# A change to a kernel

A Trainium2 kernel in raw Bass. Each change is traced through the code before it is run; then its result is given, and at the end why.

## The inputs

From the reference program:

~~~python
kernel_name = 'mk_conv_seq_d2_conv_nhwc256_r2_77eefb'
~~~

The reference program's inputs, by name, type and shape:

~~~text
x: float32 [2, 128, 128, 128]
L0_conv_n1_g: float32 [128]
L0_conv_n1_b: float32 [128]
L0_conv_n2_g: float32 [128]
L0_conv_n2_b: float32 [128]
L0_conv_w1: float32 [2, 8, 16, 16]
L0_conv_b1: float32 [2, 8, 16]
L0_conv_w2: float32 [2, 8, 16, 16]
L0_conv_b2: float32 [2, 8, 16]
L0_conv_mw1: float32 [128, 512]
L0_conv_mb1: float32 [512]
L0_conv_mw2: float32 [512, 128]
L0_conv_mb2: float32 [128]
L1_conv_n1_g: float32 [128]
L1_conv_n1_b: float32 [128]
L1_conv_n2_g: float32 [128]
L1_conv_n2_b: float32 [128]
L1_conv_w1: float32 [2, 8, 16, 16]
L1_conv_b1: float32 [2, 8, 16]
L1_conv_w2: float32 [2, 8, 16, 16]
L1_conv_b2: float32 [2, 8, 16]
L1_conv_mw1: float32 [128, 512]
L1_conv_mb1: float32 [512]
L1_conv_mw2: float32 [512, 128]
L1_conv_mb2: float32 [128]
~~~

## The kernel

This version passes the check below. Parts that the changes do not touch are left out, as marked.

~~~python
from contextlib import ExitStack
import numpy as np
import concourse.bass as bass
from concourse import mybir
F32 = mybir.dt.float32
F32R = mybir.dt.float32r
I32 = mybir.dt.int32
ALU = mybir.AluOpType
ACT = mybir.ActivationFunctionType
P = 128
IMAGES, LAYERS = 2, 2
H = W = C = 128
# ... lines 13 to 18 left out
ROWS = 4
TILES = H // ROWS
# ... lines 21 to 23 left out
BATCHES = KWS // GROUP
UNITS = 2 * BATCHES + 2
# ... lines 26 to 31 left out
LAG = 2
PAIRS = TILES // 2
RS = PAIRS + 1
Z_POOL = TILES - 2
BATCH = (2, 4, 4, 5, 5, 5, 4, 3)
# ... lines 37 to 43 left out
R_DVE = 20
# ... lines 45 to 48 left out
R_POOL0 = TILES - R_DVE
# ... lines 50 to 60 left out
def dft_constants():
# ... lines 62 to 64 left out
    scale = 1 / np.sqrt(P)
    k = np.arange(EVEN, dtype=np.float64)
    cos = np.cos(turn * np.outer(n, k)) * scale
    sin = np.sin(turn * np.outer(n, k)) * scale
    fw = np.stack([cos[:, :KWS], -sin[:, :KWS]], 2)
    fw[:, 0, 1] = cos[:, KWS]
    fh = np.concatenate([np.cos(turn * np.outer(h, k)), np.sin(turn * np.outer(h, k[1:-1]))], 1) * scale
    k_of = np.concatenate([k, -k[1:-1]])
    ih = np.concatenate([np.cos(turn * np.outer(k_of, h[:HALF + 1])),
                         np.sin(turn * np.outer(k_of, -h[HALF + 1:]))], 1) * scale
# ... lines 75 to 84 left out
class Chain:
# ... lines 86 to 93 left out
    def enter(self, trip, per, first):
        self.base, self.n, self.trip, self.per = self.base + self.n - first * per, 0, trip, per
# ... lines 96 to 98 left out
def afno(nc, x, consts, params, out):
    ctx = ExitStack()
    with ctx:
# ... lines 102 to 113 left out
        first = sb("first", [P, H, C])
# ... lines 115 to 135 left out
        FW, FH, IH, DE, DO, IDENT, REVERSE = (cst[:, i * P:(i + 1) * P] for i in range(7))
# ... lines 137 to 154 left out
        xout = sb("xout", [P, 2, ROWS, C])
# ... lines 156 to 188 left out
        ps = ctx.enter_context(nc.psum_tensor("ps", [P, 8, 512], F32))
# ... lines 190 to 192 left out
        x_in = [sem(f"x_in{b}") for b in range(len(BATCH))]
        spec_in, gain_in, raw_in, mlp_in = sem("spec_in"), sem("gain_in"), sem("raw_in"), sem("mlp_in")
        spec_built, dc_mm, spec_done = sem("spec_built"), sem("dc_mm"), sem("spec_done")
        st_pro, z_dve, z_act, z_pool, gz_done, r_done, r_dve = (
            sem(n) for n in ("st_pro", "z_dve", "z_act", "z_pool", "gz_done", "r_done", "r_dve"))
# ... lines 198 to 206 left out
        hn_done, t_mm, hi_out, lo_out = sem("hn_done"), sem("t_mm"), sem("hi_out"), sem("lo_out")
# ... lines 208 to 221 left out
        def rows(dram, h0, n):
            return dram[bass.ds(h0, n), :, :].rearrange("h w c -> w h c")
        def transfers(sp, dram, tile, j, r, done, row0, store):
            last = isinstance(j, int) and 4 * j + r == TILES - 1
            h0 = tile_of(j, r) * ROWS + (1 if r % 2 == 0 or last else 0)
            whole = [(rows(dram, h0, ROWS - last), tile[:, 1:] if last else tile, done)]
            if last:
                whole.append((rows(dram, 0, 1), tile[:, 0:1], row0))
            for far, near, signal in whole:
                sp.dma_start(far if store else near, near if store else far).then_inc(signal, 16)
# ... lines 232 to 255 left out
        def evict_a(copy, s, q, cg, r):
            dst = spec_of(s)[:, :, q, :, bass.ds(GROUP * cg, GROUP)]
# ... lines 258 to 265 left out
        def ztile(s, h0):
            return rows_of(s)[:, :, bass.ds(h0, ROWS), :].rearrange("p t h e -> p h t e")
        def gains(g):
            return pairs(g).unsqueeze(1).to_broadcast([P, ROWS, C // 2, 2])
        def evict_v(copy, s, cg, r):
            n = GROUP // 2
            return copy(v_of(s)[:, bass.ds(n * cg, n), :, :], ps[:, r].rearrange("p (t e h) -> p t h e", t=n, e=2))
        @block.sync
        def _(sp):
            def load_spectral(layer):
                p = params[layer]
                sp.dma_start(wraw[0:HALF], p["blocks"][0:HALF]).then_inc(spec_in, 16)
                for j in range(2):
                    sp.dma_start(wraw[HALF:, :, j], p["blocks"][HALF:, :, 1 - j]).then_inc(spec_in, 16)
                sp.dma_start(vectors[:, 0:3, :], p["vectors"]).then_inc(spec_in, 16)
                b2 = p["b2"].unsqueeze(0).to_broadcast([P, 2, 2, HALF])
                sp.dma_start(b2rep[:, :, :, :], b2).then_inc(spec_in, 16)
                sp.dma_start(betarow[0:1, :], p["n1_b"]).then_inc(spec_in, 16)
            def load_gain(layer):
                sp.dma_start(gain1[:, :], params[layer]["n1_g"].to_broadcast([P, C])).then_inc(gain_in, 16)
            def load_raw(layer):
                sp.dma_start(mw1raw[:, :], params[layer]["mw1"]).then_inc(raw_in, 16)
                sp.dma_start(columns[:, :], params[layer]["columns"]).then_inc(raw_in, 16)
            def load_mlp(layer):
                p = params[layer]
                sp.dma_start(mw2[:, layer], p["mw2"].rearrange("(m k) c -> k m c", m=CHUNKS)).then_inc(mlp_in, 16)
                sp.dma_start(mb2rep[:, :], p["mb2"].to_broadcast([P, C])).then_inc(mlp_in, 16)
            def load_first(b, a, n, h):
                sp.dma_start(first[:, a:a + n, :], rows(source[0], h, n)).then_inc(x_in[b], 16)
            at_row = [ROWS * sum(BATCH[:b]) for b in range(len(BATCH) + 1)]
            for b in range(len(BATCH)):
                lo, hi = at_row[b], at_row[b + 1]
                if lo <= HALF < hi:
                    load_first(b, lo, HALF - lo, lo + 1)
                    sp.dma_start(first[:, HALF, :], source[0][0]).then_inc(row0_in, 16)
                    load_first(b, HALF + 1, hi - HALF - 1, HALF + 1)
                else:
                    load_first(b, lo, hi - lo, lo + (lo < HALF))
            sp.dma_start(cst[:, :CONSTS - MASKS], consts[:, :CONSTS - MASKS]).then_inc(cst_in, 16)
# ... lines 305 to 316 stand in the diff
                sp.wait_ge(r_done, R_POOL0 + TILES * s + 4 * j + r + 1)
                to = aside[(s + 1) % 2, bass.ds(4 * j + r, 1)].rearrange("t w h c -> w (t h) c")
                sp.dma_start(to, gz[:, r]).then_inc(gz_st[r], 16)
            for s, (layer, _) in enumerate(STEPS):
                last = s == len(STEPS) - 1
                if s:
                    for i in range(2):
                        sp.wait_ge(x_st[i], 16 * (TILES // 2 * s - i))
                    sp.wait_ge(row0_st, 16 * (s - 1))
                    for r in range(4):
                        sp.wait_ge(gz_st[r], 16 * (TILES // 4) * s)
                else:
                    sp.wait_ge(early_st, 16 * EARLY)
                    sp.wait_ge(late_st, 16 * (TILES - EARLY))
                if s % IMAGES == 0:
                    load_raw(layer)
                sp.wait_ge(y_done, (UNITS + 1) * (s + 1))
                if s % IMAGES == 0:
                    load_mlp(layer)
                if not last and STEPS[s + 1][0] != layer:
                    load_gain(layer + 1)
                    load_spectral(layer + 1)
                def load(j, r):
                    sp.wait_ge(r_done, R_POOL0 + TILES * s + 4 * j + r - 3)
                    transfers(sp, source[s + 1], xnext[:, r], j, r, xn_in[r], row0_in, False)
                def load_last():
                    for r in (2, 3):
                        transfers(sp, source[s + 1], xlast[:, r - 2], TILES // 4 - 1, r, last_in, row0_in, False)
                def store(j, r):
                    sp.wait_ge(x_out, X_CREDIT + TILES * s + 4 * j + r + 1)
                    transfers(sp, target[s], xout[:, r % 2], j, r, x_st[r % 2], row0_st, True)
# ... lines 348 to 350 left out
                for n in range(TILES):
                    sp.wait_ge(ih_mm, CGROUPS * s + n + 1)
                    sp.dma_start(resid_of(s)[:, ROWS * n:ROWS * n + ROWS, :], aside[s % 2, n]).then_inc(
                        resid_in[min(n // 4, 2)], 16)
                if s:
                    sp.wait_ge(x_out, X_CREDIT + TILES * s)
                    transfers(sp, target[s - 1], xout[:, HELD % 2], HELD // 4, HELD % 4, x_st[HELD % 2], row0_st, True)
                if not last:
                    with sp.Fori(1, TILES // 4 - 1) as j:
# ... lines 360 to 373 left out
                else:
                    with sp.Fori(0, TILES // 4 - 1) as j:
# ... lines 376 to 378 left out
                        store(TILES // 4 - 1, r)
            for i in range(2):
                sp.wait_ge(x_st[i], 16 * (TILES // 2) * len(STEPS))
            sp.wait_ge(row0_st, 16 * len(STEPS))
        @block.tensor
        def _(pe):
            def dc_bias(n):
                pe.wait_ge(spec_built, n + 1)
                if n:
                    pe.wait_ge(h2_done, TILES * IMAGES * n)
                for q in range(2):
                    mm = pe.matmul(ps[:, 7, q:q + 1], w1s[0:HALF, 0, q].rearrange("p r c -> p (r c)"),
                                   beta64[0:HALF, q:q + 1], start=(q == 0), stop=True, skip_group_check=True)
                mm.then_inc(dc_mm, 1)
            def evicted(s, cg):
                if s == 0:
                    pe.wait_ge(a_act, cg + 1)
                elif cg % 2:
                    pe.wait_ge(a_dve, CGROUPS // 2 * (s - 1) + cg // 2 + 1)
                else:
                    pe.wait_ge(a_act, CGROUPS + CGROUPS // 2 * (s - 1) + cg // 2 + 1)
            def dft_w(s):
                if s:
# ... lines 402 to 407 stand in the diff
                for cg in range(CGROUPS):
                    if cg >= 4:
                        evicted(s, cg - 4)
                    for i in range(GROUP):
                        mm = pe.matmul(ps[:, 2 + cg % 4, P * i:P * i + P], rows_of(s)[:, (GROUP * cg + i) // 2, :, i % 2], FW,
                                       start=True, stop=True)
                    mm.then_inc(s1_mm, 1)
            def dft_h(s, n):
                g, q = spectrum_of(n), n % 2
                b = g // 2
                if g >= 2:
                    pe.wait_ge(g_out, 2 * BATCHES * s + g - 1)
                for i in range(GROUP):
                    mm = pe.matmul(ps[:, q, P * i:P * i + P],
                                   spec_of(s)[:, GROUP * b + i, q].rearrange("p r c -> p (r c)"), FH,
                                   start=True, stop=True)
                mm.then_inc(s2_mm, 1)
            def mix1(s, n):
                g, q = spectrum_of(n), n % 2
                alone = n in (2, 3)
                if not alone:
                    pe.wait_ge(g_out, 2 * BATCHES * s + g + 1)
                if n >= 2:
                    pe.wait_ge(u_out, UNITS * s + n - 1)
                def both(dst, src, w_even, w_odd, start):
                    pe.matmul(dst[:, :, 0:EVEN], w_even, src[:, :, 0:EVEN], start=start, stop=True,
                              skip_group_check=True)
# ... lines 435 to 440 left out
                else:
# ... lines 442 to 444 left out
                        mm = both(dst, src, even, odd, True)
                    else:
                        both(dst[:, 1:], src[:, 1:], even, odd, True)
                        both(dst[:, 0:1], src[0:HALF, 0:1], even[0:HALF], odd[0:HALF], False)
                        mm = pe.matmul(ps[:, 2 + q, 0:1], IDENT, dcbias[:, q:q + 1], start=False, stop=True,
                                       skip_group_check=True)
                mm.then_inc(m1_mm, 1)
            def mix2(s, n):
                q, kws = n % 2, 1 if n in (2, 3) else GROUP
                pe.wait_ge(o_out, UNITS * s + n + 1)
                if n >= 2:
                    pe.wait_ge(v_out, UNITS * s + n - 1)
                for i in range(kws):
                    mm = pe.matmul(ps[:, 4 + q, P * i:P * i + P], osb[:, q, i, :],
                                   w2s[:, q].rearrange("p r c -> p (r c)"), start=True, stop=True)
                mm.then_inc(m2_mm, 1)
            def filter_(s):
                for cg in (CGROUPS // 2 - 2, CGROUPS // 2 - 1):
                    evicted(s, cg)
                pe.wait_ge(x_out, X_CREDIT + TILES * s - (s > 0))
                dft_h(s, 0)
                for cg in (CGROUPS - 2, CGROUPS - 1):
                    evicted(s, cg)
# ... lines 468 to 481 stand in the diff
            def edges(s):
                pe.wait_ge(t_edge, s + 1)
                for i, m in enumerate((REVERSE, IDENT)):
                    mm = pe.matmul(ps[:, 6, 0:2 * C], m, tedge[:, i].rearrange("p k c -> p (k c)"),
                                   start=(i == 0), stop=(i == 1))
                mm.then_inc(x_mm, 1)
            def turned(s, cg):
                if cg > SOON + 3:
                    pe.wait_ge(v_act, V_ACT * s + cg // 2 + 1 + (cg - SOON - 3) // 2)
                elif cg % 2:
                    pe.wait_ge(v_dve, V_DVE * s + cg // 2 + 1)
                else:
                    pe.wait_ge(v_act, V_ACT * s + cg // 2 + 1)
            def first_pair(s, a, b):
                if a == 0:
                    pe.wait_ge(h2_done, TILES * s)
                    if s:
                        pe.wait_ge(gelu_out, CHUNKS * (TILES * s - 1) + 2)
                for cg in (b - 2, b - 1):
                    turned(s, cg)
                t = slice(GROUP // 2 * a, GROUP // 2 * b)
                for bank, m, h0 in ((6, DE, 0), (7, DO, H - ROWS)):
                    dst = ps[:, bank - (2 if a else 0), 0:ROWS * GROUP * (b - a)]
                    mm = pe.matmul(dst, m, v_of(s)[:, t, h0:h0 + ROWS, :], start=True, stop=True)
                mm.then_inc(iw_soon if a == 0 else iw_mm, 1)
            def idft_h(s):
                pe.wait_ge(y_done, (UNITS + 1) * (s + 1) - 1)
                for cg in range(CGROUPS):
                    if cg == CGROUPS // 2:
                        pe.wait_ge(y_done, (UNITS + 1) * (s + 1))
                    if cg >= 4:
                        turned(s, cg - 4)
                    for i in range(GROUP):
                        ch, q = place(GROUP * cg + i)
                        mm = pe.matmul(ps[:, cg % 4, P * i:P * i + P],
                                       y_of(s)[:, q, ch, :], IH, start=True, stop=True)
                    mm.then_inc(ih_mm, 1)
                    if cg == SOON + 1:
# ... lines 520 to 526 left out
            def idft_w(s, p):
# ... lines 528 to 531 left out
                if isinstance(p, int) and p == PAIRS - 1:
# ... lines 533 to 538 left out
            def turn(s, n, r):
                pe.wait_ge(hn_done, TILES * s + n + 1)
                if not (isinstance(n, int) and n < 2):
                    pe.wait_ge(lo_out, TILES * s + n - 1)
                for i in range(ROWS):
                    mm = pe.transpose(ps[:, 4 + r % 2, P * i:P * i + P], hn[:, r % 2, i, :], IDENT)
                mm.then_inc(t_mm, 1)
            def products(layer, r, m, bank):
                h, l = mw1h[:, layer, P * m:P * m + P], mw1l[:, layer, P * m:P * m + P]
                pe.matmul(bank, h, hth[:, r % 2, :], start=True, stop=False)
                pe.matmul(bank, h, htl[:, r % 2, :], start=False, stop=False)
                pe.matmul(bank, l, hth[:, r % 2, :], start=False, stop=True).then_inc(f1_mm, 1)
            def fc1_held(s, m):
                if m == 0:
                    pe.wait_ge(lo_out, TILES * s)
                    pe.wait_ge(y_done, (UNITS + 1) * s + 7)
                products((s - 1) // IMAGES, HELD, m, ps[:, HELD_BANK[m]])
            def fc2_held(s):
                for m in range(CHUNKS):
                    pe.wait_ge(gelu_out, CHUNKS * (TILES * s - 1) + m + 1)
                    for i in range(ROWS):
                        mm = pe.matmul(ps[:, HELD % 2, P * i:P * i + P], gel[:, HELD % 2, m, P * i:P * i + P],
                                       mw2[:, (s - 1) // IMAGES, m, :], start=(m == 0 and i == 0), stop=(m == CHUNKS - 1),
                                       skip_group_check=True)
                mm.then_inc(f2_mm, 1)
            def fc1(s, n, r, m):
                if m == 0:
                    pe.wait_ge(lo_out, TILES * s + n + 1)
                if not (isinstance(n, int) and n == 0 and m < 2):
                    pe.wait_ge(gelu_out, CHUNKS * TILES * s + CHUNKS * n + m - 1)
                products(s // IMAGES, r, m, ps[:, 2 + m % 2])
            def fc2(s, n, r, m):
                pe.wait_ge(gelu_out, CHUNKS * TILES * s + CHUNKS * n + m + 1)
                if m == 0:
                    pe.wait_ge(x_out, X_CREDIT + TILES * s + n - 1)
                for i in range(ROWS):
                    mm = pe.matmul(ps[:, r % 2, P * i:P * i + P], gel[:, r % 2, m, P * i:P * i + P], mw2[:, s // IMAGES, m, :],
# ... lines 576 to 584 stand in the diff
                    turned(s, CGROUPS - 4)
                    fc1_held(s, 2)
                first_pair(s, SOON, CGROUPS)
                if s:
                    fc1_held(s, 3)
                if s % IMAGES == 0:
                    mlp_bias(s)
                idft_w(s, 1)
                if s:
                    fc2_held(s)
                else:
                    keep_warm(14)
                turn(s, 0, 0)
                keep_warm(5)
                pe.wait_ge(mlp_w, s // IMAGES + 1)
                pe.wait_ge(mlp_b, s // IMAGES + 1)
                for m in range(CHUNKS):
                    fc1(s, 0, 0, m)
                    if m == 0:
                        turn(s, 1, 1)
                pe.wait_ge(mlp_in, MLP_IN * (s // IMAGES + 1))
                end = TILES if s == len(STEPS) - 1 else HELD
                def tile(j, r):
                    n = 4 * j + r
                    known = n if isinstance(j, int) else 4
                    for m in range(CHUNKS):
                        if known + 1 < end:
                            fc1(s, n + 1, r + 1, m)
                        fc2(s, n, r, m)
                        if m == 0 and r % 2 == 0 and known + 4 < TILES:
                            idft_w(s, 2 * j + r // 2 + 2)
                        if m == 1 and known + 2 < TILES:
# ... lines 617 to 631 left out
        def _(act):
# ... lines 633 to 635 left out
            def g_copy(s, n, q, first=False):
                act.wait_ge(s2_mm, 2 * BATCHES * s + spectrum_of(n) + 1)
                if first:
                    act.copy(nyq[HALF:P, q], ps[HALF:P, q, 0:P])
                else:
                    act.wait_ge(m1_mm, UNITS * s + n - 1)
                act.copy(gsb[:, q].rearrange("p j k -> p (j k)"), ps[:, q]).then_inc(g_out, 1)
            def e_copy(s, n, q, kws=GROUP):
                act.wait_ge(m1_mm, UNITS * s + n + 1)
                src = ps[:, 2 + q].rearrange("p (j k) -> p j k", j=GROUP)
                act.copy(usb[:, q, 0:kws, 0:EVEN], src[:, 0:kws, 0:EVEN]).then_inc(e_out, 1)
            def o_relu(s, n, q, kws=GROUP, first=False):
                act.wait_ge(u_out, UNITS * s + n + 1)
                if not first:
                    act.wait_ge(m2_mm, UNITS * s + n - 1)
# ... lines 651 to 653 left out
            def v_out_(s, cg, r):
                act.wait_ge(ih_mm, CGROUPS * s + cg + 1)
                evict_v(act.copy, s, cg, r).then_inc(v_act, 1)
            def normal(s, j, r, part):
# ... lines 658 to 662 left out
                for i in (2 * part, 2 * part + 1):
                    row = resid_of(s)[:, bass.ds(ROWS * n + i, 1), :].rearrange("p h c -> p (h c)")
                    ins = act.activation(hn[:, r % 2, i, :], row, ACT.Identity,
                                         bias=shift[:, r // 2, r % 2 * ROWS + i:r % 2 * ROWS + i + 1],
                                         scale=rstd[:, r // 2, r % 2 * ROWS + i:r % 2 * ROWS + i + 1])
# ... lines 668 to 687 left out
            for j in range(2):
                act.dma_start(wraw[HALF:, :, j], p["blocks"][HALF:, :, 1 - j]).then_inc(spec_in, 16)
            act.dma_start(vectors[:, 0:3, :], p["vectors"]).then_inc(spec_in, 16)
            b2 = p["b2"].unsqueeze(0).to_broadcast([P, 2, 2, HALF])
            act.dma_start(b2rep[:, :, :, :], b2).then_inc(spec_in, 16)
            act.dma_start(betarow[0:1, :], p["n1_b"]).then_inc(spec_in, 16)
            for b in range(len(BATCH)):
                act.wait_ge(st_pro, b + 1)
                for t in range(sum(BATCH[:b + 1]) - PRO_ACT[b], sum(BATCH[:b + 1])):
                    for i in range(ROWS):
                        h = t * ROWS + i
                        ins = act.activation(zrow(0, h), pairs(first[:, h, :]), ACT.Identity,
                                             bias=pnm[:, h:h + 1], scale=prs[:, h:h + 1])
                    ins.then_inc(z_act, 1)
            for s in range(len(STEPS)):
                if s:
                    act.wait_ge(x_out, X_CREDIT + TILES * s - 1)
                    act.wait_ge(mb2_done, TILES * s)
                for q in range(2):
                    with act.Fori(0, CGROUPS // 8) as j:
                        for r in ((0, 2) if s else range(4)):
                            a_out(s, q, j, r)
                if s:
# ... lines 711 to 718 stand in the diff
                for q in range(2):
                    e_copy(s, q, q)
                    o_relu(s, q, q, first=True)
                for q in range(2):
                    e_copy(s, 2 + q, q, kws=1)
                    o_relu(s, 2 + q, q, kws=1)
                    if q == 0:
                        g_copy(s, 4, 0)
                def batch(b, last=False):
                    n = 2 * b + 2
                    g_copy(s, n + 1, 1)
                    e_copy(s, n, 0)
                    o_relu(s, n, 0)
                    if not last:
                        g_copy(s, n + 2, 0)
                    e_copy(s, n + 1, 1)
                    o_relu(s, n + 1, 1)
                with act.Fori(1, BATCHES - 1) as b:
                    batch(b)
                batch(BATCHES - 1, last=True)
                if s:
                    gelu_held(s, 0)
                    gelu_held(s, 1)
                act.wait_ge(y_done, (UNITS + 1) * (s + 1))
# ... lines 743 to 745 left out
                for cg in (SOON, SOON + 2, *range(SOON + 4, CGROUPS)):
                    v_out_(s, cg, cg % 4)
# ... lines 748 to 761 left out
                def tile(j, r):
                    n = 4 * j + r
                    known = n if isinstance(j, int) else 4
                    for m in range(CHUNKS):
                        if m == 2 and known + 2 < TILES:
                            hi(s, n + 2, (r + 2) % 4)
                        if known + 1 < end:
                            gelu(s, n + 1, (r + 1) % 4, m)
                        if m == 0 and known + 2 < TILES:
                            normal(s, j + (r + 2) // 4, (r + 2) % 4, 1)
                        if m == 3 and known + 3 < TILES:
# ... lines 773 to 782 left out
        def _(dve):
# ... lines 784 to 800 left out
            def chain_step(b, k):
                n = ROWS * BATCH[b]
                own_rows = slice(ROWS * sum(BATCH[:b]), ROWS * sum(BATCH[:b]) + n)
# ... lines 804 to 807 left out
                elif k == 1:
                    own.add(dve.tensor_scalar(y.bitcast(I32), v.bitcast(I32), -0.5, MAGIC, ALU.mult, ALU.add))
                elif k == CHAIN - 1:
                    ins = dve.scalar_tensor_tensor(pnm[:, own_rows], pst[:, own_rows, 1], -1.0, y, ALU.mult, ALU.mult)
                    ins.then_inc(st_pro, 1)
                elif k == 2:
                    own.add(dve.scalar_tensor_tensor(t, y, 2 * THIRD, y, ALU.mult, ALU.mult))
                elif k == 4:
                    own.add(dve.scalar_tensor_tensor(t, t, 1.25 / THIRD, t, ALU.add, ALU.mult))
                elif k == 5:
                    own.add(dve.scalar_tensor_tensor(y, t, 1.875, y, ALU.add, ALU.mult))
                elif k == 6:
                    own.add(dve.tensor_tensor(t, y, y, ALU.mult))
                elif k == 8:
# ... lines 822 to 824 left out
            for b in range(len(BATCH)):
# ... lines 826 to 828 left out
                t0 = sum(BATCH[:b])
                for i in range(2 * BATCH[b]):
                    h = ROWS * t0 + 2 * i
                    src = first[:, h:h + 2, :].rearrange("p h c -> p c h")
                    ins = dve.bn_stats(pst[:, h:h + 2, :].rearrange("p h k -> p (h k)"), src)
                    if i == 2 * BATCH[b] - 1:
                        own.add(ins)
                    if b > 1:
                        for k in range(CHAIN * i // (2 * BATCH[b]), CHAIN * (i + 1) // (2 * BATCH[b])):
                            chain_step(b - 1, k)
                if b in (0, len(BATCH) - 1):
                    for k in range(CHAIN):
                        chain_step(b, k)
            own.settle()
            for b in range(len(BATCH)):
                t0 = sum(BATCH[:b])
                for t in range(t0 + PRO_POOL[b], t0 + BATCH[b] - PRO_ACT[b]):
                    for i in range(ROWS):
                        h = ROWS * t + i
                        ins = dve.tensor_scalar(zrow(0, h), pairs(first[:, h, :]), pst[:, h, 1:2], prs[:, h:h + 1],
                                                ALU.subtract, ALU.mult)
                    ins.then_inc(z_dve, 1)
            scale_spectral(0)
            def a_out(s, q, j, r):
# ... lines 853 to 859 stand in the diff
                    dve.wait_ge(z_act, sum(PRO_ACT))
# ... lines 861 to 867 stand in the diff
                own.settle()
                dve.tensor_tensor(first[:, h, :], first[:, h, :], tmp, ALU.add).then_inc(r_dve, 1)
            def combine(s, n, q, kws=GROUP):
                dve.wait_ge(e_out, UNITS * s + n + 1)
                odd = ps[:, 2 + q].rearrange("p (j k) -> p j k", j=GROUP)[:, 0:kws, EVEN:]
                u = usb[:, q, 0:kws, :]
                ops = (ALU.add, ALU.subtract) if kws > 1 else (ALU.subtract, ALU.add)
                dve.tensor_tensor(u[:, :, EVEN:], u[:, :, 1:KWS], odd, ops[1])
                ins = dve.tensor_tensor(u[:, :, 1:KWS], u[:, :, 1:KWS], odd, ops[0])
                ins.then_inc(u_out, 1)
            def shrink(s, n, b, q, kws=GROUP):
                dve.wait_ge(m2_mm, UNITS * s + n + 1)
                bias = b2cols[:, q].unsqueeze(2).to_broadcast([P, HALF, kws, 2])
                v, cl = vsb[:, q, :, 0:kws], csb[:, q, :, 0:kws]
                src = ps[:, 4 + q, 0:P * kws].rearrange("p (j r c) -> p c j r", j=kws, r=2)
                dve.tensor_tensor(v, src, bias, ALU.add).then_inc(v_out, 1)
                dve.wait_ge(v_out, UNITS * s + n + 1)
                own.add(dve.tensor_scalar(cl, v, -LAM, LAM, ALU.max, ALU.min))
                own.settle()
                if kws == 1 or isinstance(b, int) and b == 0:
                    edge = yedge[:, 0 if kws > 1 else 1, :, :, q].rearrange("p r c -> p c r")
                    ins = dve.tensor_tensor(edge, v[:, :, 0], cl[:, :, 0], ALU.subtract)
                    if kws == 1:
# ... lines 891 to 898 left out
            def edges(s):
                dve.wait_ge(y_done, (UNITS + 1) * s + 4)
# ... lines 901 to 915 left out
            def v_out_(s, cg, r):
                dve.wait_ge(ih_mm, CGROUPS * s + cg + 1)
                evict_v(dve.tensor_copy, s, cg, r).then_inc(v_dve, 1)
# ... lines 919 to 928 left out
            def first_sums(s, a, b):
                t = slice(GROUP // 2 * a, GROUP // 2 * b)
                top, low = (by_row(resid_of(s)[:, ROWS * e:ROWS * e + ROWS, :])[:, :, t] for e in range(2))
                even, odd = (ps[:, bank - (2 if a else 0), 0:ROWS * GROUP * (b - a)].rearrange(
                    "p (t h e) -> p h t e", h=ROWS, e=2) for bank in (6, 7))
                return top, low, even, odd
            def h2_evens(s, a, b):
                top, low, even, _ = first_sums(s, a, b)
                own.add(dve.tensor_tensor(top, even, top, ALU.add))
                own.add(dve.tensor_tensor(low, even[:, ::-1], low, ALU.add))
            def h2_odds(s, a, b):
                top, low, _, odd = first_sums(s, a, b)
                own.add(dve.tensor_tensor(top, odd[:, ::-1], top, ALU.add))
                own.add(dve.tensor_tensor(low, low, odd, ALU.subtract))
            def h2(s, i, h):
                dve.wait_ge(iw_mm, PAIRS * s + 2 * i + h + 1)
                last = isinstance(i, int) and 2 * i + h == PAIRS - 1
# ... lines 946 to 961 left out
            def lower(s, n, r):
                dve.wait_ge(hi_out, TILES * s + n + 1)
                dve.tensor_tensor(htl[:, r % 2, :], ps[:, 4 + r % 2], hth[:, r % 2, :].bitcast(F32),
                                  ALU.subtract).then_inc(lo_out, 1)
            def x_new(s, i, r):
                n = 4 * i + r
                known = n if isinstance(i, int) else 4
                dve.wait_ge(f2_mm, TILES * s + n + 1)
                dve.wait_ge(mb2_done, TILES * s + n + 1)
                if not (s == 0 and known < 2):
                    dve.wait_ge(x_st[r % 2], 16 * (TILES // 2 * s) + (n - r % 2) * 8)
                if s and known == 1:
                    dve.wait_ge(row0_st, 16 * s)
                t = resid_of(s)[:, bass.ds(ROWS * n, ROWS), :].rearrange("p h c -> p (h c)")
                dve.tensor_tensor(xout[:, r % 2].rearrange("p h c -> p (h c)"), ps[:, r % 2], t, ALU.add).then_inc(
                    x_out, 1)
            def held_out(s):
                dve.wait_ge(f2_mm, TILES * s)
                dve.wait_ge(mlp_w, s // IMAGES + 1)
                dve.wait_ge(x_st[HELD % 2], 16 * (TILES // 2 * s - 1))
                dve.tensor_tensor(xout[:, HELD % 2].rearrange("p h c -> p (h c)"), ps[:, HELD % 2],
                                  hold[:, :, :].rearrange("p h c -> p (h c)"), ALU.add).then_inc(x_out, 1)
            def last_tile(s):
                dve.wait_ge(f2_mm, TILES * (s + 1))
                dve.wait_ge(mb2_done, TILES * (s + 1))
                dve.wait_ge(x_st[1], 16 * (TILES // 2 * (s + 1) - 1))
                t = resid_of(s)[:, ROWS * (TILES - 1):, :].rearrange("p h c -> p (h c)")
                dve.tensor_tensor(xout[:, 1].rearrange("p h c -> p (h c)"), ps[:, 1], t, ALU.add).then_inc(x_out, 1)
            for s in range(len(STEPS)):
                last = s == len(STEPS) - 1
                if s:
# ... lines 993 to 1000 stand in the diff
                            for r in (1, 3):
                                a_out(s, q, j, r)
                        if q == 0 and s % IMAGES == 0:
                            scale_spectral(s // IMAGES)
                combine(s, 0, 0)
                combine(s, 1, 1)
                shrink(s, 0, 0, 0)
                combine(s, 2, 0, kws=1)
                shrink(s, 1, 0, 1)
                combine(s, 3, 1, kws=1)
                shrink(s, 2, BATCHES, 0, kws=1)
                combine(s, 4, 0)
                shrink(s, 3, BATCHES, 1, kws=1)
                edges(s)
                def batch(b, last=False):
                    for q in range(2):
                        if not (last and q):
                            combine(s, 2 * b + 3 + q, 1 - q)
                        shrink(s, 2 * b + 2 + q, b, q)
                batch(1)
                edges_out(s)
                with dve.Fori(2, BATCHES - 1) as b:
# ... lines 1023 to 1026 left out
                dve.wait_ge(y_done, (UNITS + 1) * (s + 1))
# ... lines 1028 to 1040 left out
                def pair(i, h):
                    q = 2 * i + h
                    known = q if isinstance(i, int) else 4
                    main = known < PAIRS
                    nxt = not last and LAG <= known <= PAIRS
                    if main:
                        if known >= 2:
                            dve.wait_ge(hn_done, TILES * s + 2 * q - 2)
                        if known:
                            h2(s, i, h)
                        else:
                            dve.wait_ge(iw_mm, PAIRS * s + 1)
# ... lines 1053 to 1057 left out
                    if 1 <= known <= PAIRS:
                        lower(s, 2 * q - 2, (2 * h - 2) % 4)
                    if 3 <= known <= PAIRS or last and known > PAIRS:
                        x_new(s, i + (2 * h - 5) // 4, (2 * h - 5) % 4)
                    if main:
                        dve.wait_ge(h2_done, TILES * s + 2 * q + 2)
                        for e in range(2):
                            ins = bn(resid_of(s), (4 * i + 2 * h + e) * ROWS, stats[:, h, e * ROWS:(e + 1) * ROWS, :])
                    if nxt and known >= 4:
                        dve.wait_ge(z_new, Z_POOL * s + 2 * q - 6)
                    if nxt:
                        for e in range(2):
                            dve.wait_ge(xn_in[2 * h + e], 16 * ((TILES // 4 - h) * s + i))
                            rows_ = slice((2 + e) * ROWS, (3 + e) * ROWS)
                            ins = bn(xnext[:, 2 * h + e], 0, stats[:, h, rows_, :])
                    if nxt and known == PAIRS:
                        dve.wait_ge(hn_done, TILES * s + TILES - 2)
                        dve.wait_ge(row0_in, 16 * (s + 2))
                        dve.wait_ge(last_in, 16 * 2 * (s + 1))
                        for e in range(2):
                            ins = bn(xlast[:, e], 0, stats[:, h, e * ROWS:(e + 1) * ROWS, :])
                    if known == 1:
                        lower(s, 1, 1)
                    if main or nxt:
                        own.add(ins)
                        own.settle()
                        a, b = 0, 4 * ROWS if nxt else 2 * ROWS
                        inverse_std(dve, own, stats[:, h, a:b, 2], var[:, a:b], rstd[:, h, a:b], nt0[:, a:b])
# ... lines 1086 to 1091 stand in the diff
                            for k in range(ROWS):
                                row = e * ROWS + k
                                ins = dve.tensor_scalar(zrow(s + 1, h0 + k), pairs(xlast[:, e, k, :]),
                                                        rstd[:, h, row:row + 1], shift[:, h, row:row + 1],
                                                        ALU.mult, ALU.add)
                            ins.then_inc(z_dve, 1)
                    if 1 < known <= PAIRS:
# ... lines 1099 to 1105 stand in the diff
                    shift_bias(s)
                pair(0, 1)
                if s:
                    held_out(s)
                dve.wait_ge(resid_in[1], RESID_IN[1] * (s + 1))
                pair(1, 0)
                pair(1, 1)
                dve.wait_ge(resid_in[2], RESID_IN[2] * (s + 1))
                with dve.Fori(2, PAIRS // 2 - 1) as i:
                    own.enter(i, 2 * 12, 2)
                    for h in range(2):
                        pair(i, h)
                own.leave(PAIRS // 2 - 1)
                for q in range(PAIRS - 2, PAIRS + LAG):
                    pair(q // 2, q % 2)
                if last:
                    last_tile(s)
        @block.gpsimd
        def _(pool):
            own = Chain(pool, pool_own)
            def build_spectral(n):
                pool.wait_ge(spec_in, SPEC_IN * (n + 1))
                if n:
                    pool.wait_ge(y_done, (UNITS + 1) * IMAGES * n)
                for dst, raw, cols in ((w1s[:, 0], wraw[:, 0], ((0, 1), (1, 0))), (w1s[:, 1], wraw[:, 0], ((1, 0), (0, 2))),
                                       (w2s[:, :], wraw[:, 1], ((0, 1), (1, 0)))):
                    for col, (j, sign) in enumerate(cols):
                        src = raw[:, j].unsqueeze(2).to_broadcast([P, 2, BLOCKS, BLOCK])
                        m = mask[:, sign, :].unsqueeze(1).unsqueeze(3).to_broadcast([P, 2, BLOCKS, BLOCK])
                        to = dst[:, :, col, :].rearrange("p q (b o) -> p q b o", b=BLOCKS)
                        own.add(pool.tensor_tensor(to, src, m, ALU.mult))
                own.add(pool.tensor_copy(b2cols[:, :, :, :], b2rep[:, :, :, :].rearrange("p q r c -> p q c r")))
                own.settle()
                pool.nop().then_inc(spec_built, 1)
            def scale(s, h0, tmp):
                pool.tensor_tensor(by_row(tmp), ztile(s, h0), gains(gain1[:, :]), ALU.mult).then_inc(gz_done, 1)
            def residual(to, xtile, tmp):
                pool.tensor_tensor(to, xtile, tmp, ALU.add).then_inc(r_done, 1)
            pool.wait_ge(mask_in, 16)
            build_spectral(0)
            for b in range(len(BATCH)):
                pool.wait_ge(st_pro, b + 1)
                for t in range(sum(BATCH[:b]), sum(BATCH[:b]) + PRO_POOL[b]):
                    for i in range(ROWS):
                        h = t * ROWS + i
                        ins = pool.tensor_scalar(zrow(0, h), pairs(first[:, h, :]), prs[:, h:h + 1], pnm[:, h:h + 1],
                                                 ALU.mult, ALU.add)
                    ins.then_inc(z_pool, 1)
            pool.wait_ge(gain_in, 16)
# ... lines 1155 to 1167 stand in the diff
                    pool.wait_ge(gain_in, 16 * 2)
                    build_spectral(STEPS[s + 1][0])
                pool.wait_ge(mlp_in, MLP_IN * (s // IMAGES + 1))
                def z_rows(j, r):
                    h0 = ROWS * tile_of(j, r)
                    for k in range(ROWS):
                        row = (2 + r % 2) * ROWS + k
                        ins = pool.tensor_scalar(zrow(s + 1, h0 + k), pairs(xnext[:, r, k, :]), rstd[:, r // 2, row:row + 1],
                                                 shift[:, r // 2, row:row + 1], ALU.mult, ALU.add)
                    ins.then_inc(z_new, 1)
                def bias(s, j, r):
                    t = resid_of(s)[:, bass.ds(ROWS * (4 * j + r), ROWS), :]
                    b = mb2rep[:, :].unsqueeze(1).to_broadcast([P, ROWS, C])
                    if 4 * j + r == HELD and not last:
                        pool.wait_ge(x_out, X_CREDIT + TILES * s)
                        pool.tensor_tensor(hold[:, :, :], t, b, ALU.add).then_inc(mb2_done, 1)
                    else:
                        pool.tensor_tensor(t, t, b, ALU.add).then_inc(mb2_done, 1)
                def ready(j, r):
                    pool.wait_ge(rs_done, RS * s + 2 * (j + 1) + r // 2 + 1)
                def scaled(j, r):
                    m = 4 * j + r
                    if m < Z_POOL:
# ... lines 1191 to 1195 left out
                    scale(s + 1, ROWS * tile_of(j, r), gz[:, r])
                def added(j, r):
                    m = 4 * j + r
                    pool.wait_ge(gz_done, R_POOL0 + TILES * s + m + 1)
                    residual(gz[:, r], xnext[:, r] if m < Z_POOL else xlast[:, r - 2], gz[:, r])
# ... lines 1201 to 1227 left out
def kernel(**inputs):
# ... lines 1229 to 1258 left out
    params = [{n: given(f"L{layer}_{n}", a) for n, a in laid_out(layer).items()} for layer in range(LAYERS)]
# ... lines 1260 to 1263 left out
~~~

## The check

Each version is built for the chip and then run in the instruction-level simulator with its race detector on. The run must end, and the outputs must be finite and agree with the reference within bounds. A version can fail by a data race, a semaphore race, a deadlock, NaN or inf, wrong values, a read of memory that it has not written, or a refusal by the build. The simulator fills memory that was never written with NaN and refuses most reads of bytes that still belong to an earlier tile.

## Change 1, to the kernel above

~~~diff
--- before.py
+++ after.py
@@ -305,12 +305,12 @@
             load_gain(0)
             def slot_of(t):
                 return 2 * t if t < TILES // 2 else 2 * (TILES - 1 - t) + 1
-            turns = sorted(range(TILES), key=lambda t: 2 * t + 1 if t < R_POOL0 else t - R_POOL0)
+            turns = sorted(range(TILES), key=lambda t: t if t < R_DVE else 2 * (t - R_DVE) + 1)
             for t in turns:
-                if t < R_POOL0:
-                    sp.wait_ge(r_done, t + 1)
-                else:
-                    sp.wait_ge(r_dve, t - R_POOL0 + 1)
+                if t < R_DVE:
+                    sp.wait_ge(r_dve, t + 1)
+                else:
+                    sp.wait_ge(r_done, t - R_DVE + 1)
                 sp.dma_start(aside[0, slot_of(t)], first[:, ROWS * t:ROWS * t + ROWS, :]).then_inc(
                     early_st if t < EARLY else late_st, 16)
             def put_aside(s, j, r):
@@ -402,6 +402,9 @@
                     pe.wait_ge(z_new, Z_POOL * s)
                     pe.wait_ge(z_dve, Z_DVE0 + 2 * s)
                 else:
+                    pe.wait_ge(st_pro, len(BATCH) - 1)
+                    for _ in range(12):
+                        pe.matmul(ps[:, 2, 0:P], IDENT, FH, start=True, stop=True)
                     pe.wait_ge(z_dve, Z_DVE0)
                     pe.wait_ge(z_act, sum(PRO_ACT))
                     pe.wait_ge(z_pool, sum(PRO_POOL))
@@ -468,14 +471,21 @@
                 dft_h(s, 1)
                 pe.wait_ge(spec_done, 1 + s // IMAGES)
                 mix1(s, 0)
+                if s:
+                    pe.wait_ge(lo_out, TILES * s)
+                soon = 4
                 for n in range(UNITS):
-                    if 4 <= n + 2 < UNITS:
-                        dft_h(s, n + 2)
                     if n + 1 < UNITS:
                         mix1(s, n + 1)
-                    elif s:
-                        fc1_held(s, 0)
-                        fc1_held(s, 1)
+                    if soon < UNITS and (n == 0 or n >= 2):
+                        dft_h(s, soon)
+                        soon += 1
+                    if n == UNITS - 2 and not s:
+                        keep_warm(2, 6)
+                    if n == UNITS - 1 and not s:
+                        keep_warm(7, 6)
+                    if n >= UNITS - 2 and s:
+                        fc1_held(s, n - UNITS + 2)
                     mix2(s, n)
                     if n == 5:
                         edges(s)
@@ -576,9 +586,9 @@
                                    start=(m == 0 and i == 0), stop=(m == CHUNKS - 1), skip_group_check=True)
                 if m == CHUNKS - 1:
                     mm.then_inc(f2_mm, 1)
-            def keep_warm(n):
+            def keep_warm(n, bank=2):
                 for _ in range(n):
-                    pe.matmul(ps[:, 2, 0:P], IDENT, FH, start=True, stop=True)
+                    pe.matmul(ps[:, bank, 0:P], IDENT, FH, start=True, stop=True)
             def mlp(s):
                 turned(s, SOON + 3)
                 if s:
@@ -711,8 +721,6 @@
                     for r in range(4):
                         act.wait_ge(gz_st[r], 16 * (TILES // 4) * s)
                 else:
-                    act.wait_ge(r_done, R_POOL0)
-                    act.wait_ge(r_dve, R_DVE)
                     act.wait_ge(early_st, 16 * EARLY)
                 for q in range(2):
                     g_copy(s, q, q, first=True)
@@ -853,7 +861,7 @@
                 dve.wait_ge(s1_mm, CGROUPS * s + CGROUPS // 2 * q + 4 * j + r + 1)
                 evict_a(dve.tensor_copy, s, q, 4 * j + r, r).then_inc(a_dve, 1)
             def residual(t):
-                if t == R_POOL0:
+                if t == 0:
                     dve.wait_ge(gain_in, 16)
                     own.add(dve.tensor_copy(ps[:, 7, C:2 * C], gain1[:, :]))
                     dve.wait_ge(z_dve, Z_DVE0)
@@ -861,7 +869,7 @@
                     dve.wait_ge(z_pool, sum(PRO_POOL))
                     own.settle()
                 else:
-                    dve.wait_ge(r_dve, t - R_POOL0)
+                    dve.wait_ge(r_dve, t)
                 h = slice(ROWS * t, ROWS * t + ROWS)
                 tmp = ps[:, 6].rearrange("p (h c) -> p h c", h=ROWS)
                 own.add(dve.tensor_tensor(by_row(tmp), ztile(0, ROWS * t), gains(ps[:, 7, C:2 * C]), ALU.mult))
@@ -993,8 +1001,9 @@
                     dve.wait_ge(x_out, X_CREDIT + TILES * s - 1)
                     dve.wait_ge(mb2_done, TILES * s)
                 if s == 0:
-                    for t in range(R_POOL0, TILES):
+                    for t in range(R_DVE):
                         residual(t)
+                    dve.wait_ge(r_done, R_POOL0)
                 else:
                     for q in range(2):
                         with dve.Fori(0, CGROUPS // 8) as j:
@@ -1086,6 +1095,7 @@
                         dve.scalar_tensor_tensor(shift[:, h, a:b], stats[:, h, a:b, 1], -1.0, rstd[:, h, a:b],
                                                  ALU.mult, ALU.mult).then_inc(rs_done, 1)
                     if nxt and known == PAIRS:
+                        x_new(s, i - 1, 0)
                         dve.wait_ge(rs_done, RS * (s + 1))
                         for e in range(2):
                             h0 = ROWS * tile_of(TILES // 4 - 1, 2 + e)
@@ -1099,7 +1109,7 @@
                         lower(s, 2 * q - 1, (2 * h - 1) % 4)
                     if known > PAIRS and not last:
                         x_new(s, i + (2 * h - 5) // 4, (2 * h - 5) % 4)
-                    if known >= 2:
+                    if known >= 2 and not (nxt and known == PAIRS):
                         x_new(s, i + (2 * h - 4) // 4, 2 * h)
                 pair(0, 0)
                 if s % IMAGES == 0:
@@ -1155,13 +1165,14 @@
             pool.wait_ge(z_pool, sum(PRO_POOL))
             pool.wait_ge(z_act, sum(PRO_ACT))
             pool.wait_ge(z_dve, Z_DVE0)
-            for t in range(R_POOL0):
-                if t >= 2:
-                    pool.wait_ge(r_done, t - 1)
-                h = slice(ROWS * t, ROWS * t + ROWS)
-                scale(0, ROWS * t, xout[:, t % 2])
-                pool.wait_ge(gz_done, t + 1)
-                residual(first[:, h, :], first[:, h, :], xout[:, t % 2])
+            for i in range(R_POOL0):
+                if i >= 2:
+                    pool.wait_ge(r_done, i - 1)
+                h0 = ROWS * (R_DVE + i)
+                h = slice(h0, h0 + ROWS)
+                scale(0, h0, xout[:, i % 2])
+                pool.wait_ge(gz_done, i + 1)
+                residual(first[:, h, :], first[:, h, :], xout[:, i % 2])
             for s in range(len(STEPS)):
                 last = s == len(STEPS) - 1
                 if not last and STEPS[s + 1][0] != STEPS[s][0]:
~~~

### Trace

1. The hunks in diff order.
 - SP `turns`: tiles 0–19 wait `r_dve`, tiles 20–31 wait `r_done`; touches `first`, `aside`, `early_st`/`late_st`.
 - PE `dft_w`, s=0: waits `st_pro` ≥ 7, then 12 matmuls into bank 2.
 - PE `filter_`: new order of `dft_h`/`mix1`, a `lo_out` wait, `keep_warm` in bank 6, `fc1_held` split.
 - `keep_warm` takes a bank.
 - ACT: waits on `r_done` and `r_dve` removed at s=0.
 - DVE `residual`: starts at t=0 and counts `r_dve` from there; `range(R_DVE)`, then a wait on `r_done` ≥ 12.
 - DVE `pair`: `x_new` at known==PAIRS moves ahead of the z rows.
 - Pool: residuals of tiles 20–31, `xout[:, i % 2]`.

2. SP. R_DVE=20 and R_POOL0=12. Tile 0 waits `r_dve` ≥ 1 and tile 19 ≥ 20; tile 20 waits `r_done` ≥ 1 and tile 31 ≥ 12. DVE increments once per t in 0..19, and Pool once per i in 0..11 on tile 20+i, so every wait names its own tile. Sorted order starts 0, 1, 20, 2; neither producer needs SP's later work, as `load_gain(0)` precedes. Totals 20 and 12 still match `R_POOL0 + TILES * s`.

3. DVE residuals. `residual(0)` copies the gain into bank 7, waits `z_dve`, `z_act`, `z_pool` and settles, so no reader of `first` remains. For t ≥ 1, `r_dve` ≥ t shows the previous add, reader of bank 6, complete. PE in this phase writes banks 0–5; `dc_bias(0)` uses bank 7, but `scale_spectral(0)` precedes the residuals on DVE. Its body is left out and the order is unchanged. Pool's `xout` slot is reused only after `r_done` ≥ i-1, which covers item i-2: at i=2, item 0; at i=11, item 9.

4. Warm-up matmuls. Are IDENT and FH loaded? They lie in `cst` with FW. The original `dft_w` goes from the z waits straight to matmuls reading FW, with no constants wait in between. That wait must therefore come before `dft_w` in PE's order or be implied by the z waits; the z producers shown do not use `cst`. The exact wait on `cst_in` is left out. `st_pro` reaches 8 from DVE alone, so ≥ 7 is met. Bank 2 is next written by PE itself with `start=True`.

5. Filter order. BATCHES=16, UNITS=34; `spectrum_of` is left out, but the counts fit g=n for n<2 and g=n-2 from 4. The new PE sequence is:
 - n=0: mix1(1), dft_h(4), mix2(0).
 - n=1: mix1(2), mix2(1).
 - n=2: mix1(3), dft_h(5), mix2(2).
 - General n: mix1(n+1), dft_h(n+3), mix2(n).
 - n=30: dft_h(33), the last.

 dft_h(4) overwrites bank 0 after `g_out` ≥ 1; the counted copy of unit 0 follows the `nyq` copy on ACT, whose queue is strict FIFO in the Trainium skill's PSUM page. dft_h(5) takes bank 1 after `g_out` ≥ 2. In general dft_h(n+3) needs `g_out` ≥ n, exactly what mix1(n+1) just waited for.

6. Can the order lock? ACT runs g0, g1, e0, o0, e1, o1, e2, o2, g4, e3, o3, then per batch g5, e4, o4, g6, e5, o5. g4 needs `s2_mm` ≥ 3, from dft_h(4) at n=0, and `m1_mm` ≥ 3, from mix1(2) at n=1. mix1(4) at n=3 needs g4. g5 needs dft_h(5), issued at n=2, and mix1(5) comes at n=4.

 In a middle trip, n=10, mix1(11) needs g11 and combine(9). g11 follows o9, which needs `m2_mm` ≥ 8, from mix2(7). mix2(10) needs o10 and shrink(8). DVE does combine(n+1) before shrink(n), and mix1(n+1) precedes mix2(n). At the end, mix1(33) at n=32 needs g33, whose dft_h came at n=30. No cycle closes.

 mix1 still waits `u_out` ≥ n-1 before reusing bank 2+q, and g_copy still waits for mix1(n-2).

7. Bank 6 and the held products. `edges` writes bank 6 at n=5, and DVE's `edges_out` consumes it after `batch(1)`. At n=32 the preceding mix1(33) waits `u_out` ≥ 32; combine(31) comes after `edges_out` in DVE's FIFO. `first_pair` later overwrites bank 6 on PE. So the 2 and 7 warm-ups meet no reader.

 `HELD_BANK` is left out, but `first_pair` waits for two held gelus before writing banks 6 and 7. `fc1_held(s, 0)` keeps its `y_done` ≥ 35s+7 wait. Its move to n=32 follows the last mix1, and `fc1_held(s, 1)` stays at n=33. The `lo_out` ≥ 32s wait is met by the previous step's lower(31), which needs nothing from this filter.

8. Removed ACT waits: what did they protect? ACT still waits `early_st`, and each early store follows its own residual, so reuse of early rows of `first` is covered. Later steps guard the same copies with `gz_st`, which fits buffers sharing the `gz` space; the allocations are left out.

 DVE now waits `r_done` ≥ 12 before `combine(0)`. Thus Pool's reads of z and `xout` precede DVE's later writes, including `x_new` at s=0, which has no `x_st` wait for known < 2. ACT can run only g0, g1 and e0 before o0 needs `u_out` ≥ 1, which comes after that wait. The exposure is `gsb`, `nyq` and `usb[:, 0]` against z, `xout` or the later rows of `first`. No printed line shows such an overlap.

9. Moved `x_new`. At known=16, i=8, h=0: old call x_new(8-1, 0), new call x_new(i-1, 0); both are tile 28. Tile 27 still comes first, and 29 and 30 follow in pair 17, so `x_out` counts keep their order.

 It now waits `f2_mm` ≥ 32s+29 before lower(31) and the z rows of tiles 30 and 31. PE tile 28 needs lo_out for 29 (pair 15), turn(30) with hn 30 (rs_done of pair 15), gelu 29, and x_out of 26 (pair 15). lower(31) is needed only by fc1(31) in tile 30. `rs_done` of pair 16 is incremented just above the new call, so Pool's `ready(7, 0)` = 17 can pass.

 It also waits `mb2_done` for tile 28 and the store of tile 26. The Pool and SP tail orders are left out; a cycle would need bias(28) or store(26) to stand behind tiles 30 or 31's z. Nothing printed puts them there.

10. Weighing. Counts agree in residuals, filter and tail, and no fault follows from printed lines. The riskiest new accesses are ACT's g0, g1 and e0 without `r_done`, closed as far as visible by `act.wait_ge(early_st, 16 * EARLY)`. Second is x_new(28) ahead of the z rows. The forecast is a pass, with residual risk in hidden allocation and hidden tail order.

Verdict before the run: it passes the check (chance of passing: 80 in 100).

### Result

The version failed with a data race.

~~~text
PsumBankConflict: PSUM bank conflict (core 0): PE WRITE(ps) and the earlier DVE READ(ps) both use PSUM bank 5, partitions 0-31, and nothing orders them: the earlier instruction is DVE instruction #829 and engine PE is only synchronized with DVE instructions through #828.
Prior Instruction I-11060 : DVE TensorTensor wait:S[hi_out]>=32 out=[dt.float32r@htl_82_set+512:[[1024, 128], [1, 512]]] in=[dt.float32@ps_set+2560:[[4096, 128], [1, 512]], dt.float32@hth_81_set+512:[[1024, 128], [1, 512]]] op=AluOpType.subtract  update:S[lo_out]++1
Current Instruction I-2748 :  PE Matmult out=[dt.float32@ps_set+2560:[[4096, 128], [1, 128]]] in=[dt.float32@cst_52_set:[[908, 128], [1, 128]], dt.float32@arena1_51_set+1536:[[16384, 128], [2, 128]]] start_tensor_calc=True stop_tensor_calc=True tile_size=(128, 128) tile_position=(0, 0) 
~~~

## Trying a fix

The DVE instruction waits `hi_out` ≥ 32 and reads `ps` at 2560, bank 5: it is `lower(31)` of step 0. The PE write is the cg=3 matmul of `dft_w(1)`, bank `2 + cg % 4` = 5. PE is synchronized through DVE #828, by the code's order the last z row, since `dft_w` waits `z_dve`; `lower(31)`, #829, comes after those rows. Before the change x_new(28) followed `lower(31)`, and `fc2` of tile 30 waited for that `x_out`, which likely (`X_CREDIT` is left out) carried the order. The added `x_new(s, i - 1, 0)` precedes `lower(31)`, and the added `lo_out` wait stands in `filter_`, after `dft_w`. A repair can give PE `lo_out` ≥ 32s before `dft_w` writes bank 5. Waiting in `dft_w` keeps the early x_new.

~~~diff
--- before.py
+++ after.py
@@ -402,4 +402,5 @@
                     pe.wait_ge(z_new, Z_POOL * s)
                     pe.wait_ge(z_dve, Z_DVE0 + 2 * s)
+                    pe.wait_ge(lo_out, TILES * s)
                 else:
                     pe.wait_ge(st_pro, len(BATCH) - 1)
~~~

`lo_out` ≥ 32 is raised by `lower(31)` itself, and its own `hi_out` wait orders ACT's read of bank 5 too. No cycle is visible: `lower(31)` stands directly behind the z rows that PE already awaits, and its transpose is issued at tile 29, before `dft_w(1)` if that call follows `mlp(0)`, as is likely. The later waits on `lo_out` become redundant but harmless. The remaining risk is a second fault in steps 1 to 3, such as the held products' banks. Chance of passing: 85 in 100.

The patched version passed the check.

The run confirms that `lo_out` ≥ `TILES * s` before the groups of `dft_w` removes the conflict; the patched version was not run on a chip. It is a cure. It gives up a possible overlap: groups 0 to 2 do not write bank 5, so the wait could stand at `cg == 3`. "The later waits on `lo_out` become redundant" is false for `fc1`, which waits for `TILES * s + n + 1`, and for `turn` from n=2 on, which waits for `TILES * s + n - 1`; it fits `filter_` and `fc1_held`. The forecast's ACT read and transpose at tile 29 rest on left-out lines.

## Why change 1 failed

A TensorE write and a VectorE read of one PSUM bank and quadrant need ordering: the rule is the check's, and the Trainium skill's PSUM page has it too. Before the change, `fc2` of tile 30 gave that order through its `x_out` wait. The value of `X_CREDIT` and the call order of `mlp(0)` and `dft_w(1)` are left out; the waits of `store` show that x_new(28) raises `x_out` to `X_CREDIT` + 29. Bank 4 was already safe: `lower(30)` precedes the z rows. On a chip an overlap raises `PSUM_COLLISION`, and an early write destroys the data; not run there.

The trace in hindsight. Step 9 went wrong. It said "lower(31) is needed only by fc1(31) in tile 30" and tested the moved `x_new` only for the order of its `x_out` counts and for deadlock. For s=0 `fc1(s, n + 1, ...)` is guarded by `known + 1 < end`, with `end` equal to `HELD`, so the held tile's products come as `fc1_held` in the next step. The question left out was which PE wait had used x_new(28)'s `x_out` increment to prove `lower(31)` complete. The printed `pe.wait_ge(x_out, X_CREDIT + TILES * s + n - 1)`, at s=0 and n=30, gives `X_CREDIT` + 29 and answers it; bank `2 + cg % 4` in `dft_w` against `4 + r % 2` in `lower` gives the conflict.

Step 7 found the new `lo_out` wait satisfiable but not that it stood too late: `filter_` waits for evictions of `dft_w`'s groups. A `lo_out` wait newly added in the same change as the moved `x_new` was a hint to ask what ordering the move had lost. Step 10's pass falls with step 9.

To carry over. When an incrementing instruction moves earlier on its engine, list the instructions it moved past and find which waits on its semaphore had covered their reads and writes; then check that something still orders each of these before the first access on another engine that conflicts with it.
